# A change to a kernel

A Trainium2 kernel in Tile for eight cores. Each change is traced through the code before it is run; then its result is given, and at the end why.

## The inputs

From the reference program:

~~~python
kernel_name = 'mk_seq_preln_d1_jaxref_r8_87dfdf'
~~~

The reference program's inputs, by name, type and shape, before any split over the cores:

~~~text
L0_attn_x: bfloat16 [4, 1024, 128]
L0_attn_ln_gamma: bfloat16 [128]
L0_attn_ln_beta: bfloat16 [128]
L0_attn_w_qkv: bfloat16 [128, 3072]
L0_attn_w_out: bfloat16 [1024, 128]
L0_attn_b_out: bfloat16 [128]
L0_ffn_w_gate: bfloat16 [352, 128]
L0_ffn_w_up: bfloat16 [352, 128]
L0_ffn_w_down: bfloat16 [128, 352]
~~~

## The kernel

This version passes the check below.

~~~python
import numpy as np
import concourse.bass as bass
import concourse.tile as tile
from concourse import mybir
from concourse.masks import make_identity
F32 = mybir.dt.float32
BF = mybir.dt.bfloat16
I32 = mybir.dt.int32
F16 = mybir.dt.float16
R = mybir.dt.float32r
SHIFT = 4.0
RL_MIN = 1e-5
RL_MAX = 20.0
ALU = mybir.AluOpType
ACT = mybir.ActivationFunctionType
AX = mybir.AxisListType
EPS = 1e-5
MAGIC = 1.5 * 2.0**22
BIAS = 1.0 - 2.0**-22
def input_shard_spec():
    return {}
def _rope_table():
    inv_freq = 1.0 / 10000.0 ** (np.arange(0, 64, 2, dtype=np.float64) / 64)
    tab = np.zeros((2, 128, 2, 512), np.float32)
    for half in range(2):
        pos = np.zeros(512)
        for j in range(4):
            pos[j * 128 : (j + 1) * 128] = half * 512 + 4 * np.arange(128) + j
        for part in range(128):
            ang = pos * inv_freq[part % 32]
            tab[half, part, 0] = np.cos(ang)
            tab[half, part, 1] = np.sin(ang) * (-1.0 if (part // 32) % 2 == 0 else 1.0)
    return tab.astype(np.float16)
def _rsqrt(nc, pool, var, n, tag):
    y = pool.tile([128, n], F32, name=f"rs_y_{tag}")
    a = pool.tile([128, n], F32, name=f"rs_a_{tag}")
    h = pool.tile([128, n], F32, name=f"rs_h_{tag}")
    nc.vector.tensor_scalar(y[:].bitcast(I32), var.bitcast(I32), -0.5, 1597463007.0, ALU.mult, ALU.add)
    nc.vector.tensor_scalar(h[:], var, -0.5, None, ALU.mult)
    yield "op"
    for _ in range(2):
        if n == 1:
            nc.vector.scalar_tensor_tensor(a[:], y[:], h[:], y[:], ALU.mult, ALU.mult)
        else:
            nc.vector.tensor_tensor(a[:], y[:], y[:], ALU.mult)
            yield "op"
            nc.vector.tensor_tensor(a[:], a[:], h[:], ALU.mult)
        yield "op"
        nc.vector.scalar_tensor_tensor(y[:], a[:], 1.5, y[:], ALU.add, ALU.mult)
        yield "op"
    return y
def _quant(nc, pool, src, dst, n, tag, eng=None, half=False, rest=("op",)):
    eng = eng or nc.vector
    c = 0.5 if half else 1.0
    nb = n // 16
    v3 = lambda ap: ap.rearrange("p (b k) -> p b k", k=16)
    am = pool.tile([128, nb], F32, name=f"q_am_{tag}")
    s = pool.tile([128, nb], F32, name=f"q_s_{tag}")
    sb = pool.tile([128, nb], F32, name=f"q_sb_{tag}")
    inv = pool.tile([128, nb], F32, name=f"q_i_{tag}")
    v = pool.tile([128, n], F32, name=f"q_v_{tag}")
    m = pool.tile([128, n], F32, name=f"q_m_{tag}")
    nc.vector.tensor_reduce(am[:], v3(src), AX.X, ALU.max, apply_absolute_value=True)
    yield "op"
    nc.vector.tensor_scalar(sb[:], am[:], 1.0 / (6.0 * BIAS), 1e-12 / (c * BIAS), ALU.mult, ALU.max)
    nc.gpsimd.tensor_scalar(s[:], am[:], c / 6.0, 1e-12, ALU.mult, ALU.max)
    yield "op"
    nc.vector.reciprocal(inv[:], sb[:])
    yield "op"
    bc = lambda t: t[:].unsqueeze(2).to_broadcast([128, nb, 16])
    eng.tensor_tensor(v3(v[:]), v3(src), bc(inv), ALU.mult)
    yield from rest
    nc.vector.tensor_scalar(m[:].bitcast(I32), v[:].bitcast(I32), 0x7F800000, None, ALU.bitwise_and)
    yield "op"
    nc.vector.tensor_scalar(m[:], m[:], 1.0, MAGIC, ALU.max, ALU.mult)
    yield "op"
    eng.tensor_tensor(v[:], v[:], m[:], ALU.add)
    yield from rest
    eng.tensor_tensor(v[:], v[:], m[:], ALU.subtract)
    yield from rest
    eng.tensor_tensor(v3(dst), v3(v[:]), bc(s), ALU.mult)
    yield from rest
def kernel(tc, ins, outs):
    nc = tc.nc
    x = ins["L0_attn_x"]
    wqkv = ins["L0_attn_w_qkv"]
    wout = ins["L0_attn_w_out"]
    out = outs[0]
    tab_d = nc.inline_tensor(_rope_table(), name="rope_tab")
    from contextlib import ExitStack
    with ExitStack() as es:
        cst = es.enter_context(tc.sbuf_pool(name="cst", bufs=1))
        wk = es.enter_context(tc.sbuf_pool(name="wk", bufs=2))
        ptp = es.enter_context(tc.sbuf_pool(name="ptp", bufs=6))
        fk = es.enter_context(tc.sbuf_pool(name="fk", bufs=3))
        psS = es.enter_context(tc.psum_pool(name="psS", bufs=2))
        psO = es.enter_context(tc.psum_pool(name="psO", bufs=1))
        psM = es.enter_context(tc.psum_pool(name="psM", bufs=2))
        nc.scalar.preload_act_table(ACT.Exp)
        pid = nc.sync.partition_id()
        hh = nc.sync.snap(pid % 2)
        bat = nc.sync.snap(pid // 2)
        oh = 1 - hh
        xr = x[:, :, :].rearrange("b (h p j) d -> b h p (j d)", h=2, p=128, j=4)
        xin = [cst.tile([128, 512], BF, name=f"xin{b}") for b in range(2)]
        tab = [cst.tile([128, 2, 512], F16, name=f"tab{b}") for b in range(2)]
        wsb = cst.tile([128, 3, 512], BF, name="wsb")
        wo = cst.tile([128, 4, 128], BF, name="wo")
        gam = cst.tile([128, 1], BF, name="gam")
        bet = cst.tile([128, 1], BF, name="bet")
        bo = cst.tile([1, 128], BF, name="bo")
        fw = cst.tile([128, 1120], BF, name="fw")
        nc.sync.dma_start(
            out=xin[0][:], in_=xr[bass.ds(bat, 1), bass.ds(oh, 1)].rearrange("o q p f -> p (o q f)")
        )
        wv4 = wqkv[:, :].rearrange("k (t h c) -> k t h c", t=3, h=2)
        nc.sync.dma_start(
            out=wsb[:], in_=wv4[:, :, bass.ds(hh, 1), :].rearrange("k t o c -> k t (o c)")
        )
        nc.sync.dma_start(out=tab[0][:], in_=tab_d[bass.ds(oh, 1)].rearrange("o p t f -> p (o t) f"))
        nc.sync.dma_start(
            out=xin[1][:], in_=xr[bass.ds(bat, 1), bass.ds(hh, 1)].rearrange("o q p f -> p (o q f)")
        )
        nc.sync.dma_start(out=tab[1][:], in_=tab_d[bass.ds(hh, 1)].rearrange("o p t f -> p (o t) f"))
        nc.sync.dma_start(
            out=wo[:],
            in_=wout[:, :].rearrange("(h c p) n -> p h c n", h=2, p=128)[:, bass.ds(hh, 1)].rearrange(
                "p o c n -> p (o c) n"
            ),
        )
        nc.scalar.dma_start(out=gam[:], in_=ins["L0_attn_ln_gamma"][:].unsqueeze(1))
        nc.scalar.dma_start(out=bet[:], in_=ins["L0_attn_ln_beta"][:].unsqueeze(1))
        ident = cst.tile([128, 128], F32, name="ident")
        make_identity(nc, ident[:])
        shift = cst.tile([128, 1], F32, name="shift")
        nc.gpsimd.memset(shift[:], -SHIFT)
        vaug = cst.tile([128, 8, 8, 65], F16, name="vaug")
        nc.gpsimd.memset(vaug[:, :, :, 64:65], 1.0)
        nc.gpsimd.memset(fw[96:128, :], 0.0)
        ones1 = cst.tile([1, 128], BF, name="ones1")
        nc.gpsimd.memset(ones1[:], 1.0)
        nc.sync.dma_start(out=bo[:], in_=ins["L0_attn_b_out"][:].unsqueeze(0))
        for i, nm in enumerate(("L0_ffn_w_gate", "L0_ffn_w_up")):
            w = ins[nm]
            base = i * 384
            nc.sync.dma_start(
                out=fw[:, base : base + 256].rearrange("p (c k) -> p c k", c=2),
                in_=w[0:256, :].rearrange("(c p) k -> p c k", p=128),
            )
            nc.sync.dma_start(out=fw[0:96, base + 256 : base + 384], in_=w[256:352, :])
        nc.sync.dma_start(out=fw[:, 768:1120], in_=ins["L0_ffn_w_down"][:, :])
        wr = cst.tile([128, 5, 512], R, name="wr")
        wor = cst.tile([128, 4, 128], R, name="wor")
        gamf = cst.tile([128, 2], F32, name="gamf")
        xnT = [cst.tile([128, 512], R, name=f"xnT{b}") for b in range(2)]
        def run(g):
            while True:
                try:
                    next(g)
                except StopIteration as e:
                    return e.value
        def ln_block(b):
            st = wk.tile([128, 4, 6], F32, name="ln_st")
            mv = wk.tile([128, 4, 2], F32, name="ln_mv")
            vv = wk.tile([128, 4], F32, name="ln_vv")
            for j in range(4):
                nc.vector.bn_stats(st[:, j], xin[b][:, j * 128 : (j + 1) * 128])
                yield "op"
            for j in range(4):
                nc.vector.bn_aggr(mv[:, j], st[:, j])
                yield "op"
            nc.vector.tensor_scalar(vv[:], mv[:, :, 1], 1.0 + EPS, EPS * EPS, ALU.mult, ALU.add)
            yield "op"
            rs = yield from _rsqrt(nc, wk, vv[:], 4, "ln")
            xh = wk.tile([128, 512], F32, name="xh")
            for j in range(4):
                nc.vector.tensor_scalar(
                    xh[:, j * 128 : (j + 1) * 128],
                    xin[b][:, j * 128 : (j + 1) * 128],
                    mv[:, j, 0:1],
                    rs[:, j : j + 1],
                    ALU.subtract,
                    ALU.mult,
                )
                yield "op"
            tp = psM.tile([128, 512], F32, name="m")
            for j in range(4):
                nc.tensor.transpose(tp[:, j * 128 : (j + 1) * 128], xh[:, j * 128 : (j + 1) * 128], ident[:])
            nc.vector.tensor_scalar(xnT[b][:], tp[:], gamf[:, 0:1], gamf[:, 1:2], ALU.mult, ALU.add)
        qT = [[cst.tile([128, 512], F16, name=f"qT{p}{b}") for b in range(2)] for p in range(4)]
        kT = [[cst.tile([128, 512], F16, name=f"kT{p}{b}") for b in range(2)] for p in range(4)]
        def rope(t, p, b, eng):
            dst = (qT if t == 0 else kT)[p][b]
            pa = psM.tile([128, 512], F32, name="m")
            nc.tensor.matmul(pa[:], wr[:, t, p * 128 : (p + 1) * 128], xnT[b][:], start=True, stop=True)
            pb = psM.tile([128, 512], F32, name="m")
            nc.tensor.matmul(pb[:], wr[:, 3 + t, p * 128 : (p + 1) * 128], xnT[b][:], start=True, stop=True)
            m1 = wk.tile([128, 512], F16, name="rp1")
            m2 = wk.tile([128, 512], F16, name="rp2")
            nc.vector.tensor_tensor(m1[:], pa[:], tab[b][:, 0], ALU.mult)
            yield "step"
            nc.vector.tensor_tensor(m2[:], pb[:], tab[b][:, 1], ALU.mult)
            eng.tensor_tensor(dst[:], m1[:], m2[:], ALU.add)
            yield "step"
        def vproj(kt, on_act=False):
            b, j = divmod(kt, 4)
            pv = psM.tile([128, 512], F32, name="m")
            nc.tensor.matmul(pv[:], xnT[b][:, j * 128 : (j + 1) * 128], wr[:, 2], start=True, stop=True)
            src = pv[:].rearrange("p (h d) -> p h d", d=64)
            if on_act:
                nc.scalar.copy(vaug[:, kt, :, 0:64], src)
            else:
                nc.vector.tensor_copy(vaug[:, kt, :, 0:64], src)
        rl_all = cst.tile([128, 64], F32, name="rl_all")
        ve_all = cst.tile([128, 4], F32, name="ve_all")
        rl_n = [0]
        send0 = cst.tile([128, 512], F32, name="send0")
        every0 = cst.tile([128, 8, 512], F32, name="every0")
        part = cst.tile([128, 512], F32, name="part")
        res = [cst.tile([128, 128], BF, name=f"res{q}") for q in range(4)]
        every = [cst.tile([128, 8, 128], BF, name=f"every{q+1}") for q in range(4)]
        wqT = cst.tile([128, 2, 352], R, name="wqT")
        wdT = cst.tile([128, 3, 128], R, name="wdT")
        xb = cst.tile([128, 512], F32, name="xb")
        on0 = cst.tile([128, 4, 4, 128], F32, name="on0")
        oT0 = cst.tile([128, 4, 4, 128], R, name="oT0")
        fq = cst.tile([128, 1120], F32, name="fq")
        def wconv(t):
            wsv = wsb[:, t].rearrange("p (h two f) -> p h two f", two=2, f=32)
            wrv = wr[:, 3 + t].rearrange("p (h two f) -> p h two f", two=2, f=32)
            nc.gpsimd.tensor_copy(wrv[:, :, 0], wsv[:, :, 1])
            nc.gpsimd.tensor_copy(wrv[:, :, 1], wsv[:, :, 0])
        G, V = nc.gpsimd, nc.vector
        def wtrans(i):
            tp = psM.tile([128, 384], F32, name="m")
            for c in range(3):
                w = 128 if (c < 2 or i < 2) else 96
                nc.tensor.transpose(
                    tp[0:w, c * 128 : (c + 1) * 128],
                    fq[:, i * 384 + c * 128 : i * 384 + c * 128 + w],
                    ident[:],
                )
            if i < 2:
                nc.vector.tensor_copy(wqT[:, i], tp[:, 0:352])
            else:
                nc.vector.tensor_copy(wdT[:, 0:2].rearrange("p c f -> p (c f)"), tp[:, 0:256])
                nc.vector.tensor_copy(wdT[0:96, 2], tp[0:96, 256:384])
        def norm(o, dst):
            rl = rl_all[:, rl_n[0] : rl_n[0] + 4]
            rl_n[0] += 4
            nc.vector.reciprocal(rl, o[:, :, 64])
            nc.vector.tensor_tensor(dst, o[:, :, 0:64], rl.unsqueeze(2).to_broadcast([128, 4, 64]), ALU.mult)
        def otr0(p):
            tp = psM.tile([128, 512], F32, name="m")
            for qt in range(4):
                nc.tensor.transpose(tp[:, qt * 128 : (qt + 1) * 128], on0[:, p, qt], ident[:])
            nc.vector.tensor_copy(oT0[:, p].rearrange("p q f -> p (q f)"), tp[:])
        def oproj0():
            po = psM.tile([128, 512], F32, name="m")
            for qt in range(4):
                for p in range(4):
                    nc.tensor.matmul(
                        po[:, qt * 128 : (qt + 1) * 128], oT0[:, p, qt], wor[:, p], start=(p == 0), stop=(p == 3)
                    )
            nc.vector.tensor_copy(send0[:], po[:])
        def exchange0():
            inc = cc.remote_dma_broadcast_einops(
                every0[:], send0[:], remote_sem=cc.sems[0], repeat="R p f -> S p R f"
            )
            cc.wait_inc(cc.sems[0], inc, acquire=[every0[:]])
            nc.sync.dma_start(
                out=part[:],
                in_=every0[:]
                .rearrange("p (b h) f -> p b h f", h=2)[:, bass.ds(bat, 1), bass.ds(oh, 1), :]
                .rearrange("p o q f -> p (o q f)"),
            )
        def emit_S(st):
            s = psS.tile([128, 2, 512], F32, name="s")
            if st[0] == 0:
                _, p, kt = st
                for h in range(2):
                    hs = slice(h * 64, h * 64 + 64)
                    nc.tensor.matmul(
                        s[:, h],
                        kT[p][kt // 4][hs, (kt % 4) * 128 : (kt % 4 + 1) * 128],
                        qT[p][0][hs, :],
                        start=True,
                        stop=True,
                    )
            else:
                _, qt, p, k4 = st
                for kk in range(4):
                    for h in range(2):
                        hs = slice(h * 64, h * 64 + 64)
                        nc.tensor.matmul(
                            s[:, h, kk * 128 : (kk + 1) * 128],
                            kT[p][k4][hs, kk * 128 : (kk + 1) * 128],
                            qT[p][1][hs, qt * 128 : (qt + 1) * 128],
                            start=True,
                            stop=True,
                        )
            return s
        cur = {}
        def emit_PV(st, pt):
            if st[0] == 0:
                _, p, kt = st
                if kt == 0:
                    cur["oa"] = [psO.tile([128, 4, 65], F32, name=f"o{i}") for i in range(2)]
                oa = cur["oa"]
                for qt in range(4):
                    for h in range(2):
                        nc.tensor.matmul(
                            oa[qt // 2][:, (qt % 2) * 2 + h],
                            pt[:, h, qt * 128 : (qt + 1) * 128],
                            vaug[:, kt, 2 * p + h],
                            start=(kt == 0 and qt % 2 == 0 and h == 0),
                            stop=(kt == 7),
                            skip_group_check=True,
                        )
                if kt == 7:
                    for i in range(2):
                        norm(oa[i], on0[:, p, 2 * i : 2 * i + 2].rearrange("p q (h d) -> p (q h) d", d=64))
                    gens.append(block0_out(p))
            else:
                _, qt, p, k4 = st
                pp = p % 2
                if pp == 0 and k4 == 0:
                    cur["o"] = psO.tile([128, 4, 65], F32, name=f"o{p // 2}")
                if p == 0 and k4 == 0:
                    cur["on"] = wk.tile([128, 8, 64], F32, name="on")
                o, on = cur["o"], cur["on"]
                for kk in range(4):
                    for h in range(2):
                        nc.tensor.matmul(
                            o[:, pp * 2 + h],
                            pt[:, h, kk * 128 : (kk + 1) * 128],
                            vaug[:, k4 * 4 + kk, 2 * p + h],
                            start=(pp == 0 and k4 == 0 and kk == 0 and h == 0),
                            stop=(k4 == 1 and kk == 3),
                            skip_group_check=True,
                        )
                if pp == 1 and k4 == 1:
                    norm(o, on[:, (p // 2) * 4 : (p // 2) * 4 + 4])
                    if p == 3:
                        gens.append(ffn(qt, on))
        def block0_out(p):
            yield "step"
            otr0(p)
            yield "step"
            if p == 3:
                oproj0()
                yield "step"
                exchange0()
                nc.gpsimd.tensor_tensor(xb[:], xin[1][:], part[:], ALU.add)
        def ffn(qt, on):
            eng = V if qt == 3 else G
            yield "step"
            tp = psM.tile([128, 512], F32, name="m")
            for p in range(4):
                nc.tensor.transpose(
                    tp[:, p * 128 : (p + 1) * 128],
                    on[:, 2 * p : 2 * p + 2].rearrange("p h d -> p (h d)"),
                    ident[:],
                )
            oT = fk.tile([128, 512], R, name="oT")
            nc.vector.tensor_copy(oT[:], tp[:])
            yield "step"
            po = psM.tile([128, 128], F32, name="m")
            nc.tensor.matmul(po[:], ones1[:], bo[:], start=True, stop=False)
            for p in range(4):
                nc.tensor.matmul(po[:], oT[:, p * 128 : (p + 1) * 128], wor[:, p], start=False, stop=(p == 3))
            x2 = fk.tile([128, 128], F32, name="x2")
            nc.vector.tensor_tensor(x2[:], po[:], xb[:, qt * 128 : (qt + 1) * 128], ALU.add)
            yield "op"
            st = fk.tile([128, 6], F32, name="f_st")
            mv = fk.tile([128, 2], F32, name="f_mv")
            ve = ve_all[:, qt : qt + 1]
            nc.vector.bn_stats(st[:], x2[:])
            yield "op"
            nc.vector.bn_aggr(mv[:], st[:])
            yield "op"
            nc.vector.tensor_scalar(ve, mv[:, 1:2], EPS, None, ALU.add)
            yield "op"
            rs = yield from _rsqrt(nc, fk, ve, 1, "f")
            z = fk.tile([128, 128], F32, name="z")
            nc.vector.tensor_scalar(z[:], x2[:], mv[:, 0:1], rs[:], ALU.subtract, ALU.mult)
            yield "op"
            zq = fk.tile([128, 128], F32, name="zq")
            yield from _quant(nc, fk, z[:], zq[:], 128, "z")
            yield "step"
            tp = psM.tile([128, 128], F32, name="m")
            nc.tensor.transpose(tp[:], zq[:], ident[:])
            zT = fk.tile([128, 128], R, name="zT")
            nc.vector.tensor_copy(zT[:], tp[:])
            yield "step"
            g = psM.tile([128, 352], F32, name="m")
            nc.tensor.matmul(g[:], zT[:], wqT[:, 0], start=True, stop=True)
            y = psM.tile([128, 352], F32, name="m")
            nc.tensor.matmul(y[:], zT[:], wqT[:, 1], start=True, stop=True)
            if qt < 3:
                yield "step"
            th = fk.tile([128, 352], F32, name="th")
            nc.scalar.activation(th[:], g[:], ACT.Tanh, scale=0.5)
            yield "step"
            h1 = fk.tile([128, 352], F32, name="h1")
            nc.vector.scalar_tensor_tensor(h1[:], th[:], 1.0, g[:], ALU.add, ALU.mult)
            yield "op"
            nc.vector.tensor_tensor(h1[:], h1[:], y[:], ALU.mult)
            yield "op"
            hq = fk.tile([128, 352], F32, name="hq")
            yield from _quant(nc, fk, h1[:], hq[:], 352, "h", eng, half=True, rest=("op",) if qt == 3 else ("step", "step"))
            yield "step"
            tp = psM.tile([128, 384], F32, name="m")
            for c in range(3):
                w = 128 if c < 2 else 96
                nc.tensor.transpose(tp[0:w, c * 128 : (c + 1) * 128], hq[:, c * 128 : c * 128 + w], ident[:])
            hT = fk.tile([128, 3, 128], R, name="hT")
            nc.vector.tensor_copy(hT[:, 0:2].rearrange("p c f -> p (c f)"), tp[:, 0:256])
            nc.vector.tensor_copy(hT[0:96, 2], tp[0:96, 256:384])
            yield "step"
            pd = psM.tile([128, 128], F32, name="m")
            for c in range(3):
                w = 128 if c < 2 else 96
                nc.tensor.matmul(pd[:], hT[0:w, c], wdT[0:w, c], start=(c == 0), stop=(c == 2))
            nc.vector.tensor_tensor(res[qt][:], pd[:], x2[:], ALU.add)
            yield "step"
            inc = cc.remote_dma_broadcast_einops(
                every[qt][:], res[qt][:], remote_sem=cc.sems[1 + qt], repeat="R p f -> S p R f"
            )
            cc.wait_inc(cc.sems[1 + qt], inc, acquire=[every[qt][:]])
            ov = out[:, :, :].rearrange("b (h p j) d -> j p (b h) d", h=2, p=128, j=4)
            nc.sync.dma_start(out=ov[qt], in_=every[qt][:])
        def background():
            for v in (4, 6):
                vproj(v)
                vproj(v + 1)
                yield "step"
            for p in range(1, 4):
                yield from rope(1, p, 0, G)
                yield from rope(0, p, 0, G)
                yield from rope(1, p, 1, G)
                if p > 1:
                    yield from rope(0, p - 2, 1, G)
                if p == 2:
                    nc.gpsimd.tensor_copy(wor[:], wo[:])
            yield from rope(0, 2, 1, G)
            yield from rope(0, 3, 1, G)
        def wquant():
            for _ in range(8):
                yield "step"
            for _ in _quant(nc, cst, fw[:], fq[:], 1120, "w", G, rest=("step",) * 4):
                yield "step"
            for i in range(3):
                wtrans(i)
                yield "step"
        gens = []
        def advance(nops):
            live = list(gens)
            for _ in range(nops):
                for g in list(live):
                    try:
                        if next(g) == "step":
                            live.remove(g)
                    except StopIteration:
                        live.remove(g)
                        gens.remove(g)
        cc = es.enter_context(
            tc.collective(
                replica_groups=[list(range(8))], shared_outs=[every0[:]] + [e[:] for e in every], sems=5
            )
        )
        ET = mybir.EngineType
        es.enter_context(tc.manual_schedule(engines={ET.PE, ET.Activation, ET.DVE, ET.Pool}))
        wz = cst.tile([128, 512], BF, name="wz")
        nc.vector.memset(wz[:], 0.0)
        def warm(k, t):
            for i in range(k):
                nc.tensor.matmul(t, wz[:, 0:128], wz[:], start=True, stop=True)
        wt = psO.tile([128, 512], F32, name="o0")
        warm(14, wt[:])
        nc.scalar.copy(wr[:, 1], wsb[:, 1])
        nc.scalar.copy(wr[:, 0], wsb[:, 0])
        nc.scalar.copy(wr[:, 2], wsb[:, 2])
        wconv(1)
        wconv(0)
        nc.vector.tensor_copy(gamf[:, 0:1], gam[:])
        nc.vector.tensor_copy(gamf[:, 1:2], bet[:])
        l1 = ln_block(1)
        for k, _ in enumerate(ln_block(0)):
            if 8 <= k < 16 and k % 2:
                next(l1)
        warm(4, wt[:])
        rk, rq = rope(1, 0, 0, V), rope(0, 0, 0, V)
        next(rk)
        vs = [psS.tile([128, 2, 512], F32, name="s") for _ in range(2)]
        for kt in range(4):
            nc.tensor.matmul(
                vs[kt // 2][:, kt % 2], xnT[0][:, kt * 128 : (kt + 1) * 128], wr[:, 2], start=True, stop=True
            )
        for i in range(2):
            nc.scalar.copy(
                vaug[:, 2 * i : 2 * i + 2, :, 0:64], vs[i][:].rearrange("p k (h d) -> p k h d", d=64)
            )
        for _ in range(3):
            next(l1)
        next(rk)
        for _ in range(2):
            next(l1)
        next(rq)
        for _ in range(2):
            next(l1)
        next(rq)
        steps = [(0, p, kt) for p in range(4) for kt in range(8)]
        steps += [(1, qt, p, k4) for qt in range(4) for p in range(4) for k4 in range(2)]
        n = len(steps)
        S = {0: emit_S(steps[0]), 1: emit_S(steps[1])}
        run(l1)
        run(rope(1, 0, 1, V))
        gens.append(background())
        gens.append(wquant())
        P = {}
        for i in range(n):
            P[i] = ptp.tile([128, 2, 512], F16, name="pt")
            nc.scalar.activation(P[i][:], S.pop(i)[:], ACT.Exp, scale=0.125, bias=-SHIFT)
            if i:
                emit_PV(steps[i - 1], P.pop(i - 1))
            advance(5)
            if i + 2 < n:
                S[i + 2] = emit_S(steps[i + 2])
        emit_PV(steps[n - 1], P.pop(n - 1))
        while gens:
            advance(1000)
~~~

## The check

Each version is built for the chip and then run in the instruction-level simulator with its race detector on. The run must end, and the outputs must be finite and agree with the reference within bounds. A version can fail by a data race, a semaphore race, a deadlock, NaN or inf, wrong values, a read of memory that it has not written, or a refusal by the build. The simulator fills memory that was never written with NaN and refuses most reads of bytes that still belong to an earlier tile. Tile gives a tile its slot at its first write; tiles of one tag take their slots in the order in which the code first writes them, while other ready work may be reordered; a deadlock over slots is found when the kernel is built.

## Change 1, to the kernel above

~~~diff
--- before.py
+++ after.py
@@ -37,20 +37,23 @@
     h = pool.tile([128, n], F32, name=f"rs_h_{tag}")
     nc.vector.tensor_scalar(y[:].bitcast(I32), var.bitcast(I32), -0.5, 1597463007.0, ALU.mult, ALU.add)
     nc.vector.tensor_scalar(h[:], var, -0.5, None, ALU.mult)
-    yield "op"
+    yield "V", 0.14
     for _ in range(2):
         if n == 1:
             nc.vector.scalar_tensor_tensor(a[:], y[:], h[:], y[:], ALU.mult, ALU.mult)
         else:
             nc.vector.tensor_tensor(a[:], y[:], y[:], ALU.mult)
-            yield "op"
+            yield "V", 0.07
             nc.vector.tensor_tensor(a[:], a[:], h[:], ALU.mult)
-        yield "op"
+        yield "V", 0.13
         nc.vector.scalar_tensor_tensor(y[:], a[:], 1.5, y[:], ALU.add, ALU.mult)
-        yield "op"
+        yield "V", 0.07
     return y
-def _quant(nc, pool, src, dst, n, tag, eng=None, half=False, rest=("op",)):
-    eng = eng or nc.vector
+def _quant(nc, pool, src, dst, n, tag, pool_tt=False, half=False):
+    eng = nc.gpsimd if pool_tt else nc.vector
+    e = "G" if pool_tt else "V"
+    te = n * (0.0021 if pool_tt else 0.00104) + 0.07
+    t1 = n * 0.00104 + 0.07
     c = 0.5 if half else 1.0
     nb = n // 16
     v3 = lambda ap: ap.rearrange("p (b k) -> p b k", k=16)
@@ -61,25 +64,25 @@
     v = pool.tile([128, n], F32, name=f"q_v_{tag}")
     m = pool.tile([128, n], F32, name=f"q_m_{tag}")
     nc.vector.tensor_reduce(am[:], v3(src), AX.X, ALU.max, apply_absolute_value=True)
-    yield "op"
+    yield "V", t1
     nc.vector.tensor_scalar(sb[:], am[:], 1.0 / (6.0 * BIAS), 1e-12 / (c * BIAS), ALU.mult, ALU.max)
     nc.gpsimd.tensor_scalar(s[:], am[:], c / 6.0, 1e-12, ALU.mult, ALU.max)
-    yield "op"
+    yield "V", 0.08
     nc.vector.reciprocal(inv[:], sb[:])
-    yield "op"
+    yield "V", 0.07 + nb * 0.0065
     bc = lambda t: t[:].unsqueeze(2).to_broadcast([128, nb, 16])
     eng.tensor_tensor(v3(v[:]), v3(src), bc(inv), ALU.mult)
-    yield from rest
+    yield e, te
     nc.vector.tensor_scalar(m[:].bitcast(I32), v[:].bitcast(I32), 0x7F800000, None, ALU.bitwise_and)
-    yield "op"
+    yield "V", t1 / 2 + 0.03
     nc.vector.tensor_scalar(m[:], m[:], 1.0, MAGIC, ALU.max, ALU.mult)
-    yield "op"
+    yield "V", t1 / 2 + 0.03
     eng.tensor_tensor(v[:], v[:], m[:], ALU.add)
-    yield from rest
+    yield e, te
     eng.tensor_tensor(v[:], v[:], m[:], ALU.subtract)
-    yield from rest
+    yield e, te
     eng.tensor_tensor(v3(dst), v3(v[:]), bc(s), ALU.mult)
-    yield from rest
+    yield e, te
 def kernel(tc, ins, outs):
     nc = tc.nc
     x = ins["L0_attn_x"]
@@ -92,7 +95,7 @@
         cst = es.enter_context(tc.sbuf_pool(name="cst", bufs=1))
         wk = es.enter_context(tc.sbuf_pool(name="wk", bufs=2))
         ptp = es.enter_context(tc.sbuf_pool(name="ptp", bufs=6))
-        fk = es.enter_context(tc.sbuf_pool(name="fk", bufs=3))
+        fk = es.enter_context(tc.sbuf_pool(name="fk", bufs=4))
         psS = es.enter_context(tc.psum_pool(name="psS", bufs=2))
         psO = es.enter_context(tc.psum_pool(name="psO", bufs=1))
         psM = es.enter_context(tc.psum_pool(name="psM", bufs=2))
@@ -165,12 +168,12 @@
             vv = wk.tile([128, 4], F32, name="ln_vv")
             for j in range(4):
                 nc.vector.bn_stats(st[:, j], xin[b][:, j * 128 : (j + 1) * 128])
-                yield "op"
+                yield "V", 0.2
             for j in range(4):
                 nc.vector.bn_aggr(mv[:, j], st[:, j])
-                yield "op"
+                yield "V", 0.2
             nc.vector.tensor_scalar(vv[:], mv[:, :, 1], 1.0 + EPS, EPS * EPS, ALU.mult, ALU.add)
-            yield "op"
+            yield "V", 0.2
             rs = yield from _rsqrt(nc, wk, vv[:], 4, "ln")
             xh = wk.tile([128, 512], F32, name="xh")
             for j in range(4):
@@ -182,26 +185,41 @@
                     ALU.subtract,
                     ALU.mult,
                 )
-                yield "op"
+                yield "V", 0.2
             tp = psM.tile([128, 512], F32, name="m")
             for j in range(4):
                 nc.tensor.transpose(tp[:, j * 128 : (j + 1) * 128], xh[:, j * 128 : (j + 1) * 128], ident[:])
             nc.vector.tensor_scalar(xnT[b][:], tp[:], gamf[:, 0:1], gamf[:, 1:2], ALU.mult, ALU.add)
         qT = [[cst.tile([128, 512], F16, name=f"qT{p}{b}") for b in range(2)] for p in range(4)]
         kT = [[cst.tile([128, 512], F16, name=f"kT{p}{b}") for b in range(2)] for p in range(4)]
+        pm = [2]
+        resv = []
+        def take(k):
+            me = object()
+            while pm[0] < k or (resv and resv[0] is not me):
+                if k == 2 and not resv:
+                    resv.append(me)
+                yield "W", 0
+            if resv:
+                resv.pop()
+            pm[0] -= k
         def rope(t, p, b, eng):
             dst = (qT if t == 0 else kT)[p][b]
-            pa = psM.tile([128, 512], F32, name="m")
-            nc.tensor.matmul(pa[:], wr[:, t, p * 128 : (p + 1) * 128], xnT[b][:], start=True, stop=True)
-            pb = psM.tile([128, 512], F32, name="m")
-            nc.tensor.matmul(pb[:], wr[:, 3 + t, p * 128 : (p + 1) * 128], xnT[b][:], start=True, stop=True)
             m1 = wk.tile([128, 512], F16, name="rp1")
             m2 = wk.tile([128, 512], F16, name="rp2")
-            nc.vector.tensor_tensor(m1[:], pa[:], tab[b][:, 0], ALU.mult)
-            yield "step"
-            nc.vector.tensor_tensor(m2[:], pb[:], tab[b][:, 1], ALU.mult)
+            for i, m in enumerate((m1, m2)):
+                yield from take(1)
+                pa = psM.tile([128, 512], F32, name="m")
+                nc.tensor.matmul(
+                    pa[:], wr[:, 3 * i + t, p * 128 : (p + 1) * 128], xnT[b][:], start=True, stop=True
+                )
+                yield "P", 0.27
+                nc.vector.tensor_tensor(m[:], pa[:], tab[b][:, i], ALU.mult)
+                pm[0] += 1
+                if i == 0:
+                    yield "N", 0.6
             eng.tensor_tensor(dst[:], m1[:], m2[:], ALU.add)
-            yield "step"
+            yield "N", 0.94 if eng is nc.vector else 0.6
         def vproj(kt, on_act=False):
             b, j = divmod(kt, 4)
             pv = psM.tile([128, 512], F32, name="m")
@@ -232,6 +250,7 @@
             nc.gpsimd.tensor_copy(wrv[:, :, 1], wsv[:, :, 0])
         G, V = nc.gpsimd, nc.vector
         def wtrans(i):
+            yield from take(1)
             tp = psM.tile([128, 384], F32, name="m")
             for c in range(3):
                 w = 128 if (c < 2 or i < 2) else 96
@@ -240,29 +259,19 @@
                     fq[:, i * 384 + c * 128 : i * 384 + c * 128 + w],
                     ident[:],
                 )
+            yield "P", 0.5
             if i < 2:
                 nc.vector.tensor_copy(wqT[:, i], tp[:, 0:352])
             else:
                 nc.vector.tensor_copy(wdT[:, 0:2].rearrange("p c f -> p (c f)"), tp[:, 0:256])
                 nc.vector.tensor_copy(wdT[0:96, 2], tp[0:96, 256:384])
+            pm[0] += 1
+            yield "V", 0.5
         def norm(o, dst):
             rl = rl_all[:, rl_n[0] : rl_n[0] + 4]
             rl_n[0] += 4
             nc.vector.reciprocal(rl, o[:, :, 64])
             nc.vector.tensor_tensor(dst, o[:, :, 0:64], rl.unsqueeze(2).to_broadcast([128, 4, 64]), ALU.mult)
-        def otr0(p):
-            tp = psM.tile([128, 512], F32, name="m")
-            for qt in range(4):
-                nc.tensor.transpose(tp[:, qt * 128 : (qt + 1) * 128], on0[:, p, qt], ident[:])
-            nc.vector.tensor_copy(oT0[:, p].rearrange("p q f -> p (q f)"), tp[:])
-        def oproj0():
-            po = psM.tile([128, 512], F32, name="m")
-            for qt in range(4):
-                for p in range(4):
-                    nc.tensor.matmul(
-                        po[:, qt * 128 : (qt + 1) * 128], oT0[:, p, qt], wor[:, p], start=(p == 0), stop=(p == 3)
-                    )
-            nc.vector.tensor_copy(send0[:], po[:])
         def exchange0():
             inc = cc.remote_dma_broadcast_einops(
                 every0[:], send0[:], remote_sem=cc.sems[0], repeat="R p f -> S p R f"
@@ -327,7 +336,7 @@
                 if pp == 0 and k4 == 0:
                     cur["o"] = psO.tile([128, 4, 65], F32, name=f"o{p // 2}")
                 if p == 0 and k4 == 0:
-                    cur["on"] = wk.tile([128, 8, 64], F32, name="on")
+                    cur["on"] = fk.tile([128, 8, 64], F32, name="on")
                 o, on = cur["o"], cur["on"]
                 for kk in range(4):
                     for h in range(2):
@@ -344,17 +353,35 @@
                     if p == 3:
                         gens.append(ffn(qt, on))
         def block0_out(p):
-            yield "step"
-            otr0(p)
-            yield "step"
+            yield "V", 0.85
+            yield from take(1)
+            tp = psM.tile([128, 512], F32, name="m")
+            for qt in range(4):
+                nc.tensor.transpose(tp[:, qt * 128 : (qt + 1) * 128], on0[:, p, qt], ident[:])
+            yield "P", 0.6
+            nc.vector.tensor_copy(oT0[:, p].rearrange("p q f -> p (q f)"), tp[:])
+            pm[0] += 1
+            yield "V", 0.6
             if p == 3:
-                oproj0()
-                yield "step"
+                yield from take(1)
+                po = psM.tile([128, 512], F32, name="m")
+                for qt in range(4):
+                    for p in range(4):
+                        nc.tensor.matmul(
+                            po[:, qt * 128 : (qt + 1) * 128], oT0[:, p, qt], wor[:, p], start=(p == 0), stop=(p == 3)
+                        )
+                yield "P", 1.7
+                nc.vector.tensor_copy(send0[:], po[:])
+                pm[0] += 1
                 exchange0()
                 nc.gpsimd.tensor_tensor(xb[:], xin[1][:], part[:], ALU.add)
+                yield "V", 0.6
+                xb_time[0] = now[0] + 11.5
+        def until(t):
+            yield "U", t
         def ffn(qt, on):
-            eng = V if qt == 3 else G
-            yield "step"
+            yield "V", 0.42
+            yield from take(1)
             tp = psM.tile([128, 512], F32, name="m")
             for p in range(4):
                 nc.tensor.transpose(
@@ -362,108 +389,177 @@
                     on[:, 2 * p : 2 * p + 2].rearrange("p h d -> p (h d)"),
                     ident[:],
                 )
+            yield "P", 0.55
             oT = fk.tile([128, 512], R, name="oT")
             nc.vector.tensor_copy(oT[:], tp[:])
-            yield "step"
+            pm[0] += 1
+            yield "V", 0.6
+            while xb_time[0] is None:
+                yield "W", 0
+            yield "U", xb_time[0] - 0.7
+            yield from take(1)
             po = psM.tile([128, 128], F32, name="m")
             nc.tensor.matmul(po[:], ones1[:], bo[:], start=True, stop=False)
             for p in range(4):
                 nc.tensor.matmul(po[:], oT[:, p * 128 : (p + 1) * 128], wor[:, p], start=False, stop=(p == 3))
+            yield "P", 0.75
             x2 = fk.tile([128, 128], F32, name="x2")
             nc.vector.tensor_tensor(x2[:], po[:], xb[:, qt * 128 : (qt + 1) * 128], ALU.add)
-            yield "op"
+            pm[0] += 1
+            yield "V", 0.2
             st = fk.tile([128, 6], F32, name="f_st")
             mv = fk.tile([128, 2], F32, name="f_mv")
             ve = ve_all[:, qt : qt + 1]
             nc.vector.bn_stats(st[:], x2[:])
-            yield "op"
+            yield "V", 0.2
             nc.vector.bn_aggr(mv[:], st[:])
-            yield "op"
+            yield "V", 0.08
             nc.vector.tensor_scalar(ve, mv[:, 1:2], EPS, None, ALU.add)
-            yield "op"
+            yield "V", 0.07
             rs = yield from _rsqrt(nc, fk, ve, 1, "f")
             z = fk.tile([128, 128], F32, name="z")
             nc.vector.tensor_scalar(z[:], x2[:], mv[:, 0:1], rs[:], ALU.subtract, ALU.mult)
-            yield "op"
+            yield "V", 0.26
             zq = fk.tile([128, 128], F32, name="zq")
             yield from _quant(nc, fk, z[:], zq[:], 128, "z")
-            yield "step"
+            yield from take(1)
             tp = psM.tile([128, 128], F32, name="m")
             nc.tensor.transpose(tp[:], zq[:], ident[:])
+            yield "P", 0.2
             zT = fk.tile([128, 128], R, name="zT")
             nc.vector.tensor_copy(zT[:], tp[:])
-            yield "step"
+            pm[0] += 1
+            yield "V", 0.2
+            yield from take(2)
             g = psM.tile([128, 352], F32, name="m")
             nc.tensor.matmul(g[:], zT[:], wqT[:, 0], start=True, stop=True)
             y = psM.tile([128, 352], F32, name="m")
             nc.tensor.matmul(y[:], zT[:], wqT[:, 1], start=True, stop=True)
-            if qt < 3:
-                yield "step"
+            yield "P", 0.3
             th = fk.tile([128, 352], F32, name="th")
             nc.scalar.activation(th[:], g[:], ACT.Tanh, scale=0.5)
-            yield "step"
+            yield "N", 0.5 if now[0] > tail_time else 1.5
             h1 = fk.tile([128, 352], F32, name="h1")
             nc.vector.scalar_tensor_tensor(h1[:], th[:], 1.0, g[:], ALU.add, ALU.mult)
-            yield "op"
+            pm[0] += 1
+            yield "V", 0.43
             nc.vector.tensor_tensor(h1[:], h1[:], y[:], ALU.mult)
-            yield "op"
+            pm[0] += 1
+            yield "V", 0.43
             hq = fk.tile([128, 352], F32, name="hq")
-            yield from _quant(nc, fk, h1[:], hq[:], 352, "h", eng, half=True, rest=("op",) if qt == 3 else ("step", "step"))
-            yield "step"
+            yield from _quant(nc, fk, h1[:], hq[:], 352, "h", qt < 2, half=True)
+            yield from take(1)
             tp = psM.tile([128, 384], F32, name="m")
             for c in range(3):
                 w = 128 if c < 2 else 96
                 nc.tensor.transpose(tp[0:w, c * 128 : (c + 1) * 128], hq[:, c * 128 : c * 128 + w], ident[:])
+            yield "P", 0.55
             hT = fk.tile([128, 3, 128], R, name="hT")
             nc.vector.tensor_copy(hT[:, 0:2].rearrange("p c f -> p (c f)"), tp[:, 0:256])
             nc.vector.tensor_copy(hT[0:96, 2], tp[0:96, 256:384])
-            yield "step"
+            pm[0] += 1
+            yield "V", 0.53
+            yield from take(1)
             pd = psM.tile([128, 128], F32, name="m")
             for c in range(3):
                 w = 128 if c < 2 else 96
                 nc.tensor.matmul(pd[:], hT[0:w, c], wdT[0:w, c], start=(c == 0), stop=(c == 2))
+            yield "P", 0.5
             nc.vector.tensor_tensor(res[qt][:], pd[:], x2[:], ALU.add)
-            yield "step"
+            pm[0] += 1
             inc = cc.remote_dma_broadcast_einops(
                 every[qt][:], res[qt][:], remote_sem=cc.sems[1 + qt], repeat="R p f -> S p R f"
             )
+            yield "V", 0.2
+            yield "N", 2.0
             cc.wait_inc(cc.sems[1 + qt], inc, acquire=[every[qt][:]])
             ov = out[:, :, :].rearrange("b (h p j) d -> j p (b h) d", h=2, p=128, j=4)
             nc.sync.dma_start(out=ov[qt], in_=every[qt][:])
+        def vp(kt, on_act=False):
+            yield from take(1)
+            vproj(kt, on_act)
+            pm[0] += 1
+            yield ("N", 0.6) if on_act else ("V", 0.6)
+        def must(g):
+            for _ in g:
+                pass
         def background():
-            for v in (4, 6):
-                vproj(v)
-                vproj(v + 1)
-                yield "step"
+            must(l1)
+            must(rope(1, 0, 1, V))
+            yield from vp(4)
+            yield from vp(5, True)
+            yield from vp(6)
+            yield from vp(7, True)
             for p in range(1, 4):
                 yield from rope(1, p, 0, G)
-                yield from rope(0, p, 0, G)
+                yield from rope(0, p, 0, V if p == 1 else G)
+                done["q", p] = 1
+                yield "N", 0.3
                 yield from rope(1, p, 1, G)
+                done["k", p] = 1
                 if p > 1:
                     yield from rope(0, p - 2, 1, G)
                 if p == 2:
                     nc.gpsimd.tensor_copy(wor[:], wo[:])
             yield from rope(0, 2, 1, G)
             yield from rope(0, 3, 1, G)
+            done["b1"] = 1
         def wquant():
-            for _ in range(8):
-                yield "step"
-            for _ in _quant(nc, cst, fw[:], fq[:], 1120, "w", G, rest=("step",) * 4):
-                yield "step"
+            yield "U", 9.0
+            for e, d in _quant(nc, cst, fw[:], fq[:], 1120, "w", True):
+                yield e, d
+                yield "N", 1.0
             for i in range(3):
-                wtrans(i)
-                yield "step"
-        gens = []
-        def advance(nops):
-            live = list(gens)
-            for _ in range(nops):
-                for g in list(live):
-                    try:
-                        if next(g) == "step":
-                            live.remove(g)
-                    except StopIteration:
-                        live.remove(g)
-                        gens.remove(g)
+                yield from wtrans(i)
+        done = {}
+        xb_time = [None]
+        now = [0.0]
+        free = {"V": 0.0, "G": 0.0, "P": 0.0}
+        STEP = 0.96
+        tail_time = 64 * STEP
+        class Gens:
+            def __init__(self):
+                self.l = []
+            def append(self, g, ready=None):
+                self.l.append([now[0] if ready is None else ready, len(self.l), g])
+        gens = Gens()
+        def step_one(c):
+            t = max(c[0], 0.0)
+            now[0] = t
+            try:
+                e, d = next(c[2])
+            except StopIteration:
+                gens.l.remove(c)
+                return True
+            if e == "U":
+                c[0] = max(t, d)
+            elif e == "N":
+                c[0] = t + d
+            elif e == "W":
+                return False
+            else:
+                st = max(t, free[e]) if e != "P" else t
+                free[e] = st + d
+                c[0] = st + d + (0.13 if e == "V" else 0.2)
+            return True
+        def advance(T):
+            blocked = set()
+            while True:
+                cand = [c for c in gens.l if c[0] <= T and id(c) not in blocked]
+                if not cand:
+                    break
+                c = min(cand, key=lambda c: (c[0], -c[1]))
+                if step_one(c):
+                    blocked.clear()
+                else:
+                    blocked.add(id(c))
+            now[0] = T
+        def force(key):
+            while key not in done:
+                c = [c for c in gens.l if c[1] == 0][0]
+                if not step_one(c):
+                    o = min((x for x in gens.l if x is not c), key=lambda x: x[0])
+                    step_one(o)
         cc = es.enter_context(
             tc.collective(
                 replica_groups=[list(range(8))], shared_outs=[every0[:]] + [e[:] for e in every], sems=5
@@ -486,11 +582,15 @@
         nc.vector.tensor_copy(gamf[:, 0:1], gam[:])
         nc.vector.tensor_copy(gamf[:, 1:2], bet[:])
         l1 = ln_block(1)
+        run = must
         for k, _ in enumerate(ln_block(0)):
             if 8 <= k < 16 and k % 2:
                 next(l1)
-        warm(4, wt[:])
-        rk, rq = rope(1, 0, 0, V), rope(0, 0, 0, V)
+        warm(2, wt[:])
+        rk, rq = rope(1, 0, 0, G), rope(0, 0, 0, V)
+        for _ in range(8):
+            next(l1)
+        next(rk)
         next(rk)
         vs = [psS.tile([128, 2, 512], F32, name="s") for _ in range(2)]
         for kt in range(4):
@@ -501,32 +601,39 @@
             nc.scalar.copy(
                 vaug[:, 2 * i : 2 * i + 2, :, 0:64], vs[i][:].rearrange("p k (h d) -> p k h d", d=64)
             )
-        for _ in range(3):
+        next(l1)
+        next(rk)
+        next(rk)
+        next(l1)
+        next(rq)
+        next(rq)
+        next(l1)
+        must(rk)
+        must(rq)
+        for _ in range(5):
             next(l1)
-        next(rk)
-        for _ in range(2):
-            next(l1)
-        next(rq)
-        for _ in range(2):
-            next(l1)
-        next(rq)
         steps = [(0, p, kt) for p in range(4) for kt in range(8)]
         steps += [(1, qt, p, k4) for qt in range(4) for p in range(4) for k4 in range(2)]
         n = len(steps)
         S = {0: emit_S(steps[0]), 1: emit_S(steps[1])}
-        run(l1)
-        run(rope(1, 0, 1, V))
         gens.append(background())
         gens.append(wquant())
         P = {}
         for i in range(n):
             P[i] = ptp.tile([128, 2, 512], F16, name="pt")
             nc.scalar.activation(P[i][:], S.pop(i)[:], ACT.Exp, scale=0.125, bias=-SHIFT)
+            now[0] = i * STEP
             if i:
                 emit_PV(steps[i - 1], P.pop(i - 1))
-            advance(5)
+            advance(i * STEP + 0.5)
             if i + 2 < n:
-                S[i + 2] = emit_S(steps[i + 2])
+                st = steps[i + 2]
+                if st[0] == 0 and st[1]:
+                    force(("k", st[1]) if st[2] >= 4 else ("q", st[1]))
+                elif st[0] == 1:
+                    force("b1")
+                S[i + 2] = emit_S(st)
+        now[0] = n * STEP
         emit_PV(steps[n - 1], P.pop(n - 1))
-        while gens:
-            advance(1000)
+        advance(1e9)
+        assert not gens.l
~~~

### Trace

1. Hunks in order. `_rsqrt` and `_quant`: the yields become (engine, time) pairs, and `_quant` picks Pool or DVE by `pool_tt`. `fk` goes from 3 to 4 slots. `ln_block`: yields only. New `pm`, `resv` and `take` count tiles of `psM` tag "m". `rope` holds one "m" tile at a time. `wtrans` becomes a generator. `otr0` and `oproj0` are inlined in `block0_out`. Tile "on" moves from `wk` to `fk`. `ffn` takes and returns counts, waits on `xb_time`, and puts yields between the broadcast and `cc.wait_inc`. `vp`, `must`, `force` and a timed `advance` are new. The start-up order and main loop change, with `force` ahead of `emit_S`.

2. Space, in bytes per partition with small tiles rounded to 32.
`cst`: xin 2048, tab 4096, wsb 3072, wo 1024, gam/bet 64, bo 256, fw 2240, ident 512, shift 32, vaug 8320, ones1 256, wr 10240, wor 2048, gamf 32, xnT 4096, qT and kT 16384, rl/ve 288, send0 2048, every0 16384, part 2048, res 1024, every 8192, wqT 2816, wdT 1536, xb 2048, on0 8192, oT0 8192, fq 4480, wz 1024, quant "w" 1152+8960. Sum 123104.
`wk` without "on": 4352×2 = 8704. `ptp`: 2048×6 = 12288.
One `fk` set: oT 2048, x2 512, statistics 64, rsqrt 96, z and zq 1024, quant z 128+1024, zT 512, th/h1/hq 4224, quant h 384+2816, hT 1536, on 2048 = 16416; ×4 = 65664.
Total 209760. The Trainium skill's SBUF page gives about 208 KiB usable, 212992. It fits with about 3,000 bytes left; small constants the builder may add lie outside the printed lines.

3. PSUM: "s" 2×2 banks, o0 and o1 one each, "m" 2: eight banks, unchanged.

4. Start-up, run by hand. `ln_block` has 4+4+1+7+4 = 20 yields. `l1` is advanced at k = 9, 11, 13, 15 (4), then 8, then three single calls (15), then 5: exactly 20, so no StopIteration escapes. Its tail (transposes, `xnT[1]`) remains for `must(l1)`.
`rk` yields P, N, P, N and gets four `next` calls, then `must`. `rq` gets two, then `must`. Each `take(1)` finds `pm` = 2, and each read returns it to 2. `kT[0][0]` and `qT[0][0]` are therefore written before S[0] and S[1]. Both `vs` tiles are copied out before `emit_S` takes their slots.

5. Does `rope` still compute the same thing? `wr[:, 3 * i + t, ...]` gives t, then 3+t; `tab[b][:, i]` gives 0, then 1. Same operands. G adds m1 and m2, both SBUF, so Pool never touches PSUM. The two live ropes use the two slots of rp1 and rp2.

6. Are `vaug` 4..7 and `kT[0][1]` issued before their readers? At i=0 `advance(0.5)` runs background at t=0: `must(l1)`, `must(rope(1,0,1,V))`, `vp(4)`; next time 0.73. At i=1 (T=1.46), `vp(5)` and `vp(6)`; next 2.06. At i=2 (T=2.42), `vp(7)`. S for kt=4 is emitted at the end of i=2, PV for kt=4 at i=5. Both come after their writers.

7. Later heads. The first p=1 rope runs 2.66 to 4.80 and the second to 7.28, while S for (0,1,0) is needed at i=6, T=6.26. `force(("q", 1))` steps background until the key is set, and the key is set after `rope(0, p, 0, ...)` has issued its add. `("k", p)` follows `rope(1, p, 1, G)`. "b1" follows qT[0..3][1], since p=2 and p=3 issue indices 0 and 1 and the tail 2 and 3. So no S reads an unwritten head.

8. Could `force` spin? A "W" leaves c[0] alone, and the other stepped is the smallest c[0]; a blocked one chosen for ever would hang the build. Background is blocked only with `pm` = 0, needing two holders. Before "b1" at i=30 the others are wquant and one `block0_out` (each lasts about 2.5, and they start 7.68 apart). With both holding, neither is blocked, so the minimum releases. `take(2)` occurs only in `ffn`, later, so `resv` is empty. Index 0 stays background's, since the list is never empty before it ends.

9. Do "m" tiles run out? Under `manual_schedule` a tile must not need a slot whose last reader is queued, on its engine, behind work that waits for that tile. Each path takes, writes, reads, then does `pm[0] += 1`. `g` and `y` take 2, returned after each one's last read. No path calls `take` while holding. A held tile A with B released and C taken needs C to get B's slot; the page on Tile describes a free pool, so that holds. The unguarded tile of `must(l1)` is issued when `pm` is 2 and read at once.

10. A reservation: A at `take(2)` sets `resv`; later takers wait, holders finish, `pm` reaches 2, and A pops itself. `blocked.clear()` lets A be retried after any progress. The final `assert not gens.l` is met once `xb_time` is set.

11. Other producers. `block0_out(3)` starts at 30.72 and issues `oproj` near 33; earlier oT0 parts were issued by about 26, and `wor` before "b1". The shadowed `p` loop is the last use of p. `xb_time` is about 47.4, and `while xb_time[0] is None` keeps every `ffn` after the `xb` add in program order. wquant: 9.0, reduce to 10.4, Pool multiply near 14 to 17, add 21 to 24, subtract to 27.6, last multiply to 31, `wtrans` to about 36. `ffn(0)` is appended at 38.4, so `wqT` and `wdT` exist.

12. `fk` tags: each is allocated once per `ffn`, four in all, with four slots. "on" therefore never waits for an earlier `ffn`, however long they sit on `xb_time`.

13. The exchange tail: does another `ffn` between the broadcast and `cc.wait_inc` mix counts? `cc.sems[1 + qt]`, `every[qt]` and `res[qt]` are per qt, and all cores issue one order, so a wait needs only peers' earlier sends. The internals of `cc` are not printed.

14. Engine legality: `qt < 2` chooses Pool for SBUF operands only; qt 2 and 3 use DVE. Tanh reads `g`, and DVE reads it after `th`, so a dependency keeps the two engines apart in that bank, as the PSUM page demands.

15. Weighing: no fault found. Remaining doubts are the margin of about 3,000 bytes, slot choice among free "m" banks and the delayed `wait_inc`. The riskiest new access is an "m" tile taken while an older one is live; `while pm[0] < k or (resv and resv[0] is not me)` closes it. The forecast is a pass.

Verdict before the run: it passes the check (chance of passing: 80 in 100).

### Result

The version passed the check.

## Why change 1 passed

A near version deadlocked:

~~~text
concourse.bass_interp.DeadlockException: Deadlock detected!
Tile x2_1824 (needed by I-1825, InstTensorTensor from kernel.py::401) is waiting for a slot of tag 'x2' (without tag= or offset=, a tile's tag is its name) of pool 'fk' (bufs=3); all of that tag's slots are held by x2_1376, x2_1413, x2_1655.
If the tiles on a line above must be live at the same time, raise bufs= for their tag or give some of them another tag.
Core 0, ins I-1826, InstTensorScalarPtr from kernel.py::78 deadlocked waiting for instruction I-1825, InstTensorTensor from kernel.py::401 to start in instruction I-1826
[cut]
~~~

From that version to this one:

~~~diff
--- before.py
+++ after.py
@@ -96,5 +96,5 @@
         wk = es.enter_context(tc.sbuf_pool(name="wk", bufs=2))
         ptp = es.enter_context(tc.sbuf_pool(name="ptp", bufs=6))
-        fk = es.enter_context(tc.sbuf_pool(name="fk", bufs=3))
+        fk = es.enter_context(tc.sbuf_pool(name="fk", bufs=4))
         psS = es.enter_context(tc.psum_pool(name="psS", bufs=2))
         psO = es.enter_context(tc.psum_pool(name="psO", bufs=1))
@@ -194,7 +194,13 @@
         kT = [[cst.tile([128, 512], F16, name=f"kT{p}{b}") for b in range(2)] for p in range(4)]
         pm = [2]
+        resv = []
         def take(k):
-            while pm[0] < k:
+            me = object()
+            while pm[0] < k or (resv and resv[0] is not me):
+                if k == 2 and not resv:
+                    resv.append(me)
                 yield "W", 0
+            if resv:
+                resv.pop()
             pm[0] -= k
         def rope(t, p, b, eng):
~~~

The rule comes from the message: a tile waits while every slot of its tag is held. Here `manual_schedule` also fixes DVE order to the code's order. The weak place is `x2`. Each `ffn` writes it from `po` and last reads it in `nc.vector.tensor_tensor(res[qt][:], pd[:], x2[:], ALU.add)`, near the end, so an `ffn` that waits at a `take` between the two keeps its slot; the wait on `xb_time` comes before the write and holds no `x2`.

In the near version a fourth `x2`, `x2_1824`, was needed by I-1825 while `x2_1376`, `x2_1413` and `x2_1655` held all three slots. I-1826 waits behind I-1825. The adds that would free those slots are likely queued later on DVE.

`bufs=4` removes the wait altogether. `ffn` is appended once for each of four `qt` values and takes each `fk` tag once, as does "on", so four slots serve four tiles. The space holds too: 209760 bytes of about 208 KiB.

The reservation acts on timing. A `take(2)` caller could be overtaken by single takers, delaying an early `ffn`'s last read. Which hunk alone would cure the deadlock was not run.

The kernel before the change also had `bufs=3`. There every live `ffn` moved on at each `advance(5)` with no `xb_time` parking, so `ffn(0)` likely issued its last read of `x2` before `ffn(3)`'s write.

On a chip. No chip run of this version is shown, and a pass in the simulator leaves that open.

The trace in hindsight. The forecast was right. Step 12 decided it: four allocations per `fk` tag, four slots, with step 2 showing that the fourth set fits. Step 10 read the reservation correctly. Step 15 put the greatest risk on the "m" tiles, whereas the near run failed at `x2`, which step 12 had closed for every `fk` tag. Step 9 rested on a free choice among slots, and step 13 on unprinted parts of `cc`. The pass settles the builder's acceptance of the "m" order and of the margin of about 3,000 bytes. The delayed `cc.wait_inc` is harmless because it executes nothing and makes this core's later accesses to `every[qt]` wait for the count.

To carry over. When generators are rescheduled under a fixed engine order, count for each pool tag how many can at one time have written their tile and not yet issued its last read, and compare that with `bufs`.
